# A change to a kernel

A Trainium2 kernel in Tile. Each change is traced through the code before it is run; then its result is given, and at the end why.

## The inputs

From the reference program:

~~~python
kernel_name = 'mk_adaln_ffn_d1_seqx_r2_f89b1b'
~~~

The reference program's inputs, by name, type and shape:

~~~text
x: float32 [8, 1024, 512]
cond_512: float32 [8, 256]
L0_cond_weight: float32 [512, 512]
L0_cond_bias: float32 [512]
L0_cond_affine_w: float32 [512, 256]
L0_cond_affine_b: float32 [512]
L0_ffn_router_w: float32 [64, 512]
L0_ffn_e_bias: float32 [64]
L0_ffn_gate_w: float32 [64, 512, 256]
L0_ffn_up_w: float32 [64, 512, 256]
L0_ffn_down_w: float32 [64, 256, 512]
L0_ffn_sh_gate_w: float32 [512, 1024]
L0_ffn_sh_up_w: float32 [512, 1024]
L0_ffn_sh_down_w: float32 [1024, 512]
~~~

## The kernel

This version passes the check below. Parts that the changes do not touch are left out, as marked.

~~~python
from contextlib import ExitStack
import numpy as np
import concourse.bacc as bacc
import concourse.bass as bass
import concourse.tile as tile
from concourse import mybir
from concourse._compat import with_exitstack
from concourse.bass_utils import run_bass_kernel_spmd
F32 = mybir.dt.float32
F32R = mybir.dt.float32r
I32 = mybir.dt.int32
AF = mybir.ActivationFunctionType
# ... lines 13 to 15 left out
PSUM = bass.MemoryType.PSUM
IOA = bass.IndirectOffsetOnAxis
P = 128
B, L, C = 8, 1024, 512
N = B * L
WD = 256
E, K, H, HS = 64, 8, 256, 1024
G, EPG, TG = 8, 8, 4
TT = 512
NT = N // TT
# ... lines 26 to 51 stand in the diff
    nc = tc.nc
    V, S, PE, GP, SP = nc.vector, nc.scalar, nc.tensor, nc.gpsimd, nc.sync
    def sub(o, a, b):
        V.tensor_tensor(o, a, b, ALU.subtract)
    def split(hi, lo, src):
        S.copy(hi, src)
        sub(lo, src, hi.bitcast(F32))
    y_d = nc.dram_tensor("y_d", [N + NTRASH, C], F32).ap()
    yT_d = nc.dram_tensor("yT_d", [NT, P, KC * TT], F32).ap()
    tab_d = nc.dram_tensor("tab_d", [P * NSB, 2], I32).ap()
    pp = ctx.enter_context(tc.tile_pool(name="pp", bufs=1, reuse_waits="tile"))
    cs = pp.tile([P, C_END], F32, name="cs")
    ident = cs[:, C_ID:C_ID + P]
    ones = cs[:, C_ONE:C_ONE + P]
    idr = pp.tile([P, P], F32R, name="idr")
    tokw = pp.tile([P, NSB, 2], I32, name="tokw")
    iexp = pp.tile([1, NE], I32, name="iexp")
# ... lines 69 to 75 stand in the diff
    hp = dctx.enter_context(tc.tile_pool(name="hp", bufs=2, reuse_waits="tile"))
    psg = dctx.enter_context(tc.tile_pool(name="psg", bufs=3, space=PSUM, reuse_waits="tile"))
    score = rp.tile([P, NB, E], F32, name="score")
    mask = rp.tile([P, E, NB], F32, name="mask")
    ebb = rp.tile([P, E], F32, name="ebb")
    guh, gul = {}, {}
    ys = {}
    hb = {}
    def gate_up(j, c):
        yh, yl = ys[j]
        pr = []
        for q in range(2):
            p_ = psg.tile([P, TT], F32, name="gu")
            n = 0
            for k in range(KC):
                for w_, y_ in ((guh[c], yh), (guh[c], yl), (gul[c], yh)):
                    PE.matmul(p_, lhsT=w_[:, q * KC + k], rhs=y_[k], start=n == 0, stop=n == 3 * KC - 1)
                    n += 1
            pr.append(p_)
        hb[j, c] = pr
    def hidden(j, c):
        pr = hb[j, c]
        h = hp.tile([P, TT], F32, name="h", bufs=1)
        hh = hp.tile([P, TT], F32R, name="hh")
        hl = hp.tile([P, TT], F32R, name="hl")
        S.activation(h, pr[0], AF.Silu)
        V.tensor_tensor(h, h, pr[1], ALU.mult)
        split(hh, hl, h)
        hb[j, c] = (hh, hl)
    gur = {}
    def fetch_gu(hc, stage, bufs):
        gur[hc] = stage.tile([P, 2 * KC, P], F32, name="gur", bufs=bufs)
        SP.dma_start(gur[hc], shgu[hc])
    def load_gu(hc):
        raw = gur.pop(hc)
        guh[hc] = sw_of(hc).tile([P, 2 * KC, P], F32R, name=f"guh{hc}")
        gul[hc] = sw_of(hc).tile([P, 2 * KC, P], F32R, name=f"gul{hc}")
        split(guh[hc], gul[hc], raw)
# ... lines 114 to 118 left out
    rank0 = rp.tile([P, NBC, G, G], F32, name="rank0")
    V.memset(rank0, 0.0)
    def route_mask(c):
        bs = slice(c * NBC, (c + 1) * NBC)
        sb = rp.tile([P, NBC, E], F32, name="sb")
        e1 = rp.tile([P, NBC, E], F32, name="e1")
        V.tensor_tensor(sb, score[:, bs], ebb.unsqueeze(1).to_broadcast([P, NBC, E]), ALU.add)
# ... lines 126 to 128 left out
        m1 = rp.tile([P, NG], F32, name="m1")
        m2 = rp.tile([P, NG], F32, name="m2")
        cn = rp.tile([P, NG], F32, name="cn")
        V.tensor_reduce(m1, s4, axis=AX.X, op=ALU.max)
        yield 1.3
        V.tensor_tensor(e4, s4, m1.unsqueeze(2).to_broadcast([P, NG, EPG]), ALU.is_equal)
        V.tensor_reduce(cn, e4, axis=AX.X, op=ALU.add)
        yield 1.3
        V.scalar_tensor_tensor(e4, e4, -BIG, s4, ALU.mult, ALU.add)
        V.tensor_reduce(m2, e4, axis=AX.X, op=ALU.max)
        yield 1.3
        V.tensor_scalar(cn, cn, 1.5, -BIG, ALU.is_lt, ALU.mult)
        V.tensor_tensor(cn, cn, m1, ALU.add)
        V.tensor_tensor(m2, m2, cn, ALU.max)
        V.tensor_tensor(m1, m1, m2, ALU.add)
        gs = m1.rearrange("p (b g) -> p b g", g=G)
        for g in range(G):
            if g:
                V.tensor_tensor(rank0[:, :, g, :g], gs[:, :, :g], gs[:, :, g:g + 1].to_broadcast([P, NBC, g]), ALU.is_ge)
            if g < G - 1:
                V.tensor_tensor(rank0[:, :, g, g + 1:], gs[:, :, g + 1:], gs[:, :, g:g + 1].to_broadcast([P, NBC, G - 1 - g]), ALU.is_gt)
            if g == 3:
                yield 0.8
        yield 0.8
        V.tensor_reduce(cn, rank0.rearrange("p b g j -> p (b g) j"), axis=AX.X, op=ALU.add)
        V.tensor_scalar(cn, cn, TG - 0.5, -BIG, ALU.is_gt, ALU.mult)
        yield 1
        V.tensor_tensor(s4, s4, cn.unsqueeze(2).to_broadcast([P, NG, EPG]), ALU.add)
        yield 0.7
        v8 = rp.tile([P, NBC, 8], F32, name="v8")
        for b in range(NBC):
            V.max(v8[:, b], sb[:, b])
            V.match_replace(e1[:, b], v8[:, b], sb[:, b], -2.0 * BIG)
            if b == NBC // 2:
                yield 1.2
        yield 1.2
        V.tensor_scalar(mask[:, :, bs].rearrange("p e b -> p b e"), e1, -1.5 * BIG, None, ALU.is_lt)
        yield 0.7
    with ExitStack() as actx:
        wa = actx.enter_context(tc.tile_pool(name="wa", bufs=1, reuse_waits="tile"))
        xa = actx.enter_context(tc.tile_pool(name="xa", bufs=2, reuse_waits="tile"))
        psa = actx.enter_context(tc.tile_pool(name="psa", bufs=1, space=PSUM, reuse_waits="tile"))
        xs, xhl, st = {}, {}, {}
        af = xa.tile([P, 2, C], F32, name="af", tag="yf")
        SP.dma_start(af, affT.rearrange("(k p) o -> p k o", p=P))
        cd = wa.tile([P, 2, B], F32, name="cd")
        S.dma_start(cd, condT.rearrange("(k p) b -> p k b", p=P))
        vc = wa.tile([P, 2, KC], F32, name="vc")
        S.dma_start(vc, vecs)
        wr = xa.tile([P, KC, C], F32, name="wr", tag="yf")
        wv = wT.rearrange("(k p) o -> k p o", p=P)
        def load_x(j):
            xs[j] = [xa.tile([P, TT], F32, name="xr", bufs=6) for _ in range(KC)]
            for k in range(KC):
                SP.dma_start(xs[j][k], xT[j, :, k * TT:(k + 1) * TT])
        xs[0] = [xa.tile([P, TT], F32, name="xr", bufs=6) for _ in range(KC)]
        for k in range(KC):
            SP.dma_start(wr[:, k], wv[k])
            S.dma_start(xs[0][k], xT[0, :, k * TT:(k + 1) * TT])
# ... lines 188 to 199 left out
        def styles():
            ps0 = []
            for m in range(KC):
                tag = "py" if m < KC - 1 else "psm"
                ps0.append(psa.tile([P, B], F32, name="ps0", tag=tag, bufs=3 if m < KC - 1 else 1))
# ... lines 205 to 220 left out
        def demodulation():
# ... lines 222 to 230 left out
            V.tensor_tensor(t0, t0, vv, ALU.mult)
            V.tensor_scalar(t0, t0, -0.5, 1.5, ALU.mult, ALU.add)
            V.tensor_tensor(dc, dc, t0, ALU.mult)
        z = xa.tile([P, C], F32, name="z", tag="yt")
        V.memset(z, 0.0)
        for r in range(NTRASH // P):
            SP.dma_start(y_d[N + r * P:N + (r + 1) * P], z)
            SP.dma_start(out[N + r * P:N + (r + 1) * P], z)
        def split_x(j, k):
# ... lines 240 to 242 left out
            h = xa.tile([P, TT], F32R, name="xh", bufs=6)
            l = xa.tile([P, TT], F32R, name="xl", bufs=6)
            S.activation(h, xs[j][k], AF.Copy, scale=sty[:, k, b:b + 1])
            V.scalar_tensor_tensor(l, xs[j][k], sty[:, k, b:b + 1], h.bitcast(F32), ALU.mult, ALU.subtract)
            xhl[j][0].append(h)
            xhl[j][1].append(l)
        pys = {}
        def cond(j, m, each=lambda k: None):
# ... lines 251 to 254 left out
            yh.append(yp.tile([P, TT], F32R, name="yh"))
            yl.append(yp.tile([P, TT], F32R, name="yl"))
            py = psa.tile([P, TT], F32, name="py", bufs=3)
            n = 0
            for k in range(KC):
                for w_, x_ in ((wh, hs), (wh, ls), (wl, hs)):
                    PE.matmul(py, lhsT=w_[:, k, m * P:(m + 1) * P], rhs=x_[k], start=n == 0, stop=n == 3 * KC - 1)
# ... lines 262 to 264 left out
        def cond_out(j, m):
            b = j * TT // L
            yf, yh, yl = st[j]
            py = pys.pop((j, m))
            S.activation(yf[:, m], py, AF.Identity, bias=vc[:, 0, m:m + 1], scale=dc[:, m, b:b + 1])
            V.tensor_scalar(yf[:, m], yf[:, m], 256.0, -256.0, ALU.min, ALU.max)
            S.copy(yh[m], yf[:, m])
        def cond_lo(j, m):
            yf, yh, yl = st[j]
            sub(yl[m], yf[:, m], yh[m].bitcast(F32))
            rows(j, m)
            if j < NT - 1:
                SP.dma_start(yT_d[j, :, m * TT:(m + 1) * TT], yf[:, m])
        lts = {}
        def logits(j):
# ... lines 280 to 282 left out
            for k in range(KC):
                for y_ in (yh, yl):
                    PE.matmul(plt, lhsT=rhl[:, k].rearrange("p a e -> p (a e)"), rhs=y_[k], start=n == 0, stop=n == 2 * KC - 1)
                    n += 1
            lts[j] = xa.tile([P, TT], F32, name="lt")
            S.copy(lts[j], plt)
        yts = {}
        def rows(j, m):
# ... lines 291 to 294 left out
            if m == KC - 1:
                for q in range(4):
                    SP.dma_start(
                        y_d[j * TT:(j + 1) * TT, q * P:(q + 1) * P].rearrange("(t a) c -> a t c", a=32),
                        yt[32 * q:32 * q + 32].rearrange("p t m b -> p t (m b)"),
                    )
        def scores(j):
            plg = psa.tile([P, 4, 2, E], F32, name="psm")
            for s in range(4):
                PE.transpose(plg[:, s].rearrange("p a e -> p (a e)"), lts[j][:, s * P:(s + 1) * P], ident)
            lg = xa.tile([P, 4, E], F32, name="lg")
            S.copy(lg, plg[:, :, 0])
            V.tensor_tensor(lg, lg, plg[:, :, 1], ALU.add)
            S.activation(score[:, 4 * j:4 * j + 4], lg, AF.Sigmoid)
            del st[j]
            del lts[j]
        with tc.manual_schedule(engines={ET.PE, ET.Activation, ET.DVE}):
            styles()
            for j in range(NT):
# ... lines 314 to 318 left out
                for m in range(KC):
                    if j == 0 and m == 0:
                        cond(0, 0, demod_sum)
                        cond(0, 1)
                        demodulation()
                    elif j or m > 1:
                        cond(j, m)
# ... lines 326 to 333 left out
                    logits(j - 1)
                if j == 0:
                    V.tensor_copy(idr, ident)
                    split(rhl[:, :, 0], rhl[:, :, 1], rr)
                if j in GUA:
                    load_gu(GUA.index(j))
            cond_lo(NT - 1, KC - 1)
            ys[NT - 1] = st[NT - 1][1:]
            gate_up(NT - 1, 0)
            scores(NT - 2)
# ... lines 344 to 497 stand in the diff
        psb = bctx.enter_context(tc.tile_pool(name="psb", bufs=1, space=PSUM, reuse_waits="tile"))
        sbt = rctx.enter_context(tc.tile_pool(name="sbt", bufs=1, side="right", reuse_waits="tile"))
        psr = rctx.enter_context(tc.tile_pool(name="psr", bufs=1, space=PSUM, side="right", reuse_waits="tile"))
        dnh, dnl = {}, {}
        def fetch_dn(hc):
            gur["d", hc] = xb.tile([P, C], F32, name="dnr", tag="gur")
            SP.dma_start(gur["d", hc], shdn[hc * P:(hc + 1) * P])
        def load_dn(hc):
            raw = gur.pop(("d", hc))
            dnh[hc] = pools["swb"].tile([P, C], F32R, name=f"dnh{hc}")
            dnl[hc] = pools["swb"].tile([P, C], F32R, name=f"dnl{hc}")
            split(dnh[hc], dnl[hc], raw)
        def route_slots():
            for c in range(NB // NBC):
                for cost in route_mask(c):
                    yield cost
            rt = sbt.tile([P, E], F32, name="rt")
            for a in range(0, E, 16):
# ... lines 516 to 595 stand in the diff
            for i, a in enumerate(range(0, E, 8)):
                sc = rp.tile([P, 8, NB], F32, name="sc", tag="sb")
                scf = sc.rearrange("p e b -> p (e b)")
                mk = mask[:, a:a + 8]
                V.tensor_tensor_scan(scf, ones[:, 0:1].to_broadcast([P, 8 * NB]), mk.rearrange("p e b -> p (e b)"), last, ALU.mult, ALU.add)
                V.tensor_copy(car[:, i:i + 1], scf[:, 8 * NB - 1:])
                last = car[:, i:i + 1]
# ... lines 603 to 613 stand in the diff
                bl = slice(c * 8, (c + 1) * 8)
                mv = mask[:, :, bl].rearrange("p e b -> p b e")
                p8 = sbt.tile([P, 8, 8], F32, name="p8")
                for b in range(8):
                    V.max(p8[:, b], mv[:, b])
                yield 1.1
                w8 = sbt.tile([P, 8, 8], F32, name="w8")
                for k in range(K):
                    q = rp.tile([P, 8, E], F32, name="q", tag="e1")
                    V.tensor_tensor(q, mv, p8[:, :, k:k + 1].to_broadcast([P, 8, E]), ALU.is_equal)
                    V.tensor_tensor(q, q, score[:, bl], ALU.mult)
                    V.tensor_reduce(w8[:, :, k:k + 1], q, axis=AX.X, op=ALU.add)
                    yield 1.9
                ws = sbt.tile([P, 8], F32, name="ws")
                V.tensor_reduce(ws, w8, axis=AX.X, op=ALU.add)
                V.tensor_scalar(ws, ws, 1.0e-20, None, ALU.add)
                V.reciprocal(ws, ws)
                tw = twa[:, c]
                V.tensor_tensor(tw[:, :, :, 1].bitcast(F32), w8, ws.unsqueeze(2).to_broadcast([P, 8, 8]), ALU.mult)
                GP.iota(tw[:, :, :, 0], pattern=[[P, 8], [0, 8]], base=c * 8 * P, channel_multiplier=1)
                V.tensor_scalar(p8, p8, -1.0, None, ALU.add)
                si = sbt.tile([P, 8, 8], I32, name="si")
                lo = sbt.tile([P, 8, 8], I32, name="lo")
                yield 1.7
                rr_ = sbt.tile([P, 8, 8], F32, name="rr_")
                r1 = sbt.tile([P, 8, 8], F32, name="r1")
                r2 = sbt.tile([P, 8, 8], F32, name="r2")
# ... lines 641 to 647 stand in the diff
                    V.tensor_scalar(o_, rr_, gp[:, b:b + 1], gs[:, b:b + 1], ALU.is_ge, ALU.mult)
                    if b < TBITS - 1:
                        V.tensor_tensor(r1, r1, r2, ALU.max)
                V.tensor_scalar(si, si, 7, None, ALU.logical_shift_right)
                V.tensor_tensor(si, si, r1, ALU.add)
                V.scalar_tensor_tensor(ad, lo, float(NSB), si, ALU.mult, ALU.add)
                yield 1.8
                for b in range(8):
                    for k in range(K):
                        i_ = GP.indirect_dma_start(tab_d, IOA(ad[:, b, k:k + 1], 0), tw[:, b, k], None)
                        i_ = getattr(i_, "ins", i_)
                        if c or b or k:
                            tc.declare_no_dep(i_, group="slots", reason="each slot is written once")
                        tc.add_to_no_dep_group("slots", i_)
                    yield 0
# ... lines 663 to 669 stand in the diff
        def fetch_y(j, k):
            gur["y", j, k] = xb.tile([P, TT], F32, name="yr", tag="gur")
            SP.dma_start(gur["y", j, k], yT_d[j, :, k * TT:(k + 1) * TT])
        def load_y(j, k):
            yh, yl = ys.setdefault(j, ([], []))
            yh.append(yp.tile([P, TT], F32R, name="yh"))
            yl.append(yp.tile([P, TT], F32R, name="yl"))
            split(yh[k], yl[k], gur.pop(("y", j, k)))
        acc = {}
        def down(j, c):
            hh, hl = hb.pop((j, c))
            if c == 0:
                acc[j] = [psb.tile([P, C], F32, name=f"po{s}") for s in range(4)]
            for s in range(4):
                ts = slice(s * P, (s + 1) * P)
                for n, (h_, w_) in enumerate(((hh, dnh), (hh, dnl), (hl, dnh))):
                    PE.matmul(acc[j][s], lhsT=h_[:, ts], rhs=w_[c], start=c == 0 and n == 0, stop=c == HC - 1 and n == 2)
        xn = {}
        def fetch_res(j):
            for s in range(4):
                r = j * TT + s * P
                xn[s] = xb.tile([P, C], F32, name="xn", bufs=4)
                SP.dma_start(xn[s], x[r:r + P])
        def finish(j):
            for s in range(4):
                r = j * TT + s * P
                V.tensor_tensor(xn[s], xn[s], acc[j][s], ALU.add)
                SP.dma_start(out[r:r + P], xn[s])
            del acc[j]
        with tc.manual_schedule(engines={ET.PE, ET.SP, ET.Activation, ET.DVE}):
            order = [NT - 1] + list(range(NT - 1))
            steps = [(j, c) for j in order for c in range(HC)]
            todo = []
            def fetch(f, g, *a):
                f(*a)
                todo.append((g, a))
            fetch(fetch_dn, load_dn, 0)
            for i, (j, c) in enumerate(steps):
                nxt = steps[i + HC][0] if i + HC < len(steps) else None
                if i:
                    gate_up(j, c)
                now, todo[:] = todo[:], []
                if c == HC - 1:
                    for g, a in now:
# ... lines 714 to 716 left out
                if c < HC - 1:
                    for g, a in now:
                        g(*a)
                if i == len(steps) - 3:
                    assert next(rgen, None) is None
                    rctx.close()
                    c0 = cctx.enter_context(tc.tile_pool(name="c0", bufs=1, side="right", reuse_waits="tile"))
                    psc0 = cctx.enter_context(tc.tile_pool(name="psc0", bufs=1, space=PSUM, side="right", reuse_waits="tile"))
                    allot(c0, kinds, FIRST)
                    allot(psc0, pkinds, dict(pt=1))
# ... lines 727 to 735 stand in the diff
                        finish(steps[i - 1][0])
                if i + 1 < HC:
                    fetch(fetch_dn, load_dn, i + 1)
                if i + len(GUA) < HC:
                    fetch(lambda hc: fetch_gu(hc, xb, 2), load_gu, i + len(GUA))
                if nxt is not None and c >= 4:
                    for k in ((0,), (1,), (2, 3), ())[c - 4]:
                        fetch(fetch_y, load_y, nxt, k)
# ... lines 744 to 752 stand in the diff
    dctx.close()
    with cctx:
        allot(cctx.enter_context(tc.tile_pool(name="cp", bufs=1, reuse_waits="tile")), kinds, None)
        allot(cctx.enter_context(tc.tile_pool(name="psc", bufs=1, space=PSUM, reuse_waits="tile")), pkinds, None)
# ... lines 757 to 772 stand in the diff
)
def _layout(i):
    f = {k: np.asarray(v) for k, v in i.items()}
    a = {}
    x2 = f["x"].reshape(N, C)
    a["x"] = x2
    a["xT"] = x2.reshape(NT, TT, KC, P).transpose(0, 3, 2, 1).reshape(NT, P, KC * TT)
    a["condT"] = f["cond_512"].T
    a["wT"] = f["L0_cond_weight"].T
    a["vecs"] = np.stack([f["L0_cond_bias"].reshape(KC, P).T, f["L0_cond_affine_b"].reshape(KC, P).T], 1)
# ... lines 783 to 785 left out
    gu_ = lambda w: w.reshape(E, KC, 4, 32, H).transpose(0, 1, 3, 2, 4).reshape(E, P, KC * H)
    dn_ = f["L0_ffn_down_w"].reshape(E, 2, P, C).transpose(0, 2, 1, 3).reshape(E, P, 2 * C)
    a["wexp"] = np.concatenate([gu_(f["L0_ffn_gate_w"]), gu_(f["L0_ffn_up_w"]), dn_], 2)
    gu = np.stack([f["L0_ffn_sh_gate_w"], f["L0_ffn_sh_up_w"]], 0)
# ... lines 790 to 792 left out
    return {k: np.ascontiguousarray(v) for k, v in a.items()}
def kernel(**inputs):
# ... lines 795 to 797 left out
    for name, shape in _SHAPES.items():
        assert arrays[name].shape == shape, (name, arrays[name].shape)
        args.append(nc.dram_tensor(f"in_{name}", shape, F32, kind="ExternalInput").ap())
    out = nc.dram_tensor("out_0", (N + NTRASH, C), F32, kind="ExternalOutput").ap()
# ... lines 802 to 804 left out
    return r.results[0]["out_0"][:N].reshape(B, L, C)
~~~

## The check

Each version is built for the chip and then run in the instruction-level simulator with its race detector on. The run must end, and the outputs must be finite and agree with the reference within bounds. A version can fail by a data race, a semaphore race, a deadlock, NaN or inf, wrong values, a read of memory that it has not written, or a refusal by the build. The simulator fills memory that was never written with NaN and refuses most reads of bytes that still belong to an earlier tile. Tile gives a tile its slot at its first write; tiles of one tag take their slots in the order in which the code first writes them, while other ready work may be reordered; a deadlock over slots is found when the kernel is built.

## Change 1, to the kernel above

~~~diff
--- before.py
+++ after.py
@@ -26,26 +26,28 @@
 NB = N // P
 KC = C // P
 HC = HS // P
-IT = 256
-NU = N * K // IT
-NX = E // 2
-NSB = (NU + NX) * 2
+QT = 512
+NU = N * K // QT
+NX = E // 4
+NSB = (NU + NX) * 4
 NH = E
-NF = NU - NH // 2
-NE = NH + NF + NX
-NTRASH = 2 * P
-TBITS = 5
+NP = E
+NF = NU - NH // 4 - NP // 2
+NE = NH + NP + NF + NX
+NTRASH = 4 * P
+TBITS = 4
 GROUPS = [(b, 1 << b) for b in range(TBITS - 1, -1, -1)] + [(TBITS, 1)]
 BIG = 1.0e30
 C_ID, C_TRI, C_CUM, C_ONE, C_IOTA = 0, 128, 256, 320, 448
-C_END = C_IOTA + NH + NF + 16
+C_GRP = C_IOTA + NH + NP + NF
+C_END = C_GRP + 8
 def _consts():
     c = np.zeros((P, C_END), np.float32)
     c[:, C_ID:C_ID + P] = np.eye(P)
     c[:, C_TRI:C_TRI + P] = np.triu(np.ones((P, P)), 1)
     c[:E, C_CUM:C_CUM + E] = np.triu(np.ones((E, E)))
     c[:, C_ONE:C_ONE + P] = 1.0
-    c[:, C_IOTA:C_END] = np.concatenate([np.arange(NH), NH + 2 * np.arange(NF), 2 * np.arange(16)])[None, :]
+    c[:, C_IOTA:C_END] = np.concatenate([np.arange(NH), NH + 2 * np.arange(NP), NH + 2 * NP + 4 * np.arange(NF), 4 * np.arange(8)])[None, :]
     return c
 @with_exitstack
 def body(ctx, tc, xT, x, condT, wT, vecs, affT, rwT, ebias, wexp, shgu, shdn, cst, out):
@@ -69,7 +71,7 @@
     tbit = pp.tile([P, 8], I32, name="tbit")
     dctx = ExitStack()
     rctx, cctx = ExitStack(), ExitStack()
-    FIRST = dict(xgm=6, wgm=2, wdm=3, dh=1, dl=1, gh=1, gl=1, xh=1, xl=1)
+    FIRST = dict(xg=2, wg=2, wd=2, gh=1, gl=1, xh=1, xl=1)
     sw = rctx.enter_context(tc.tile_pool(name="sw", bufs=1, side="right", reuse_waits="tile"))
     rp = rctx.enter_context(tc.tile_pool(name="rp", bufs=1, side="right", reuse_waits="tile"))
     yp = dctx.enter_context(tc.tile_pool(name="yp", bufs=6, reuse_waits="tile"))
@@ -344,154 +346,202 @@
             hidden(NT - 1, 0)
             logits(NT - 1)
             scores(NT - 1)
-    wg = {"main": [None] * 2, "tail": [None] * 2}
-    wd = {"main": [None] * 3, "tail": [None] * 3}
-    xg = {"main": [None] * 6, "tail": [None] * 4}
-    gh, gl, xh, xl, dh, dl, hh, hl = ([None] * 3 for _ in range(8))
-    pt, pg, pu, po, hf = ([None] * 2 for _ in range(5))
-    oc = [None] * 4
+    wg, wd, xg, gh, gl, xh, xl, dh, dl, hh, hl, hf, oc, pt, po = ([None] * 2 for _ in range(15))
+    pg = [None] * 4
     kinds = [
-        (wg["main"], [P, 2048], F32, "wgm"), (wd["main"], [P, 1024], F32, "wdm"), (xg["main"], [P, C], F32R, "xgm"),
-        (gh, [P, 2048], F32R, "gh"), (gl, [P, 2048], F32R, "gl"), (xh, [P, KC, IT], F32R, "xh"), (xl, [P, KC, IT], F32R, "xl"),
-        (dh, [P, 1024], F32R, "dh"), (dl, [P, 1024], F32R, "dl"), (hh, [P, 2, IT], F32R, "hh"), (hl, [P, 2, IT], F32R, "hl"),
-        (hf, [P, 2, IT], F32, "hf"), (oc, [P, C], F32, "oc"),
-        (wg["tail"], [P, 2048], F32, "wgt"), (wd["tail"], [P, 1024], F32, "wdt"), (xg["tail"], [P, C], F32R, "xgt"),
+        (wg, [P, 2048], F32, "wg"), (wd, [P, 1024], F32, "wd"), (xg, [P, 4, C], F32R, "xg"),
+        (gh, [P, 2048], F32R, "gh"), (gl, [P, 2048], F32R, "gl"), (xh, [P, KC, QT], F32R, "xh"), (xl, [P, KC, QT], F32R, "xl"),
+        (dh, [P, 1024], F32R, "dh"), (dl, [P, 1024], F32R, "dl"), (hh, [P, 2, QT], F32R, "hh"), (hl, [P, 2, QT], F32R, "hl"),
+        (hf, [P, QT], F32, "hf"), (oc, [P, 4, C], F32, "oc"),
     ]
-    pkinds = [
-        (pt, [P, KC, P], F32R, "pt"), (pg, [P, 2, IT], F32, "pg"), (pu, [P, 2, IT], F32, "pu"), (po, [P, C], F32, "po"),
-    ]
+    pkinds = [(pt, [P, KC, P], F32R, "pt"), (pg, [P, QT], F32, "pg"), (po, [P, C], F32, "po")]
     def allot(pool, kinds, most):
         for lst, shape, dt, name in kinds:
             for q in range(min(len(lst), most.get(name, len(lst)) if most else len(lst))):
                 if lst[q] is None and (not most or name in most):
                     lst[q] = pool.tile(shape, dt, name=f"{name}{q}")
     held = {}
+    bank = [0]
+    turn = {"now": [], "before": []}
+    def behind():
+        turn["before"], turn["now"] = turn["now"] or turn["before"], []
+    def queued(i_):
+        i_ = getattr(i_, "ins", i_)
+        for p in turn["before"]:
+            tc.add_manual_dep(i_, p.name, mybir.DependencyInfo(mybir.DependencyClass.NoSync, mybir.DependencyReason.DATA), reason="the order of GpSimd's transfers")
+        turn["now"].append(i_)
+        return i_
+    def next_pg():
+        bank[0] += 1
+        return pg[bank[0] % 4]
     class Unit:
-        def __init__(self, unit, block, nb, rings, seq, turn, a, b):
-            self.unit, self.block, self.nb, self.t = unit, block, nb, rings
-            self.seq, self.turn, self.a, self.b = seq, turn, a, b
-            self.q = seq % 2
-            self.loaded, self.ready = "", False
-        def x(self, s):
-            r = xg[self.t]
-            return r[(2 * self.turn + s) % len(r)]
-    def load(u, when=None, parts="gdx"):
-        u.loaded += parts
+        def __init__(self, unit, block, nb, q):
+            self.unit, self.block, self.nb, self.q = unit, block, nb, q % 2
+            self.loaded, self.ready = False, False
+    def load(u, when=None):
+        u.loaded = True
         e = SP.value_load(iexp[0:1, u.unit:u.unit + 1], min_val=0, max_val=E - 1)
-        for a, ws in enumerate((wg[u.t], wd[u.t])):
-            if "gd"[a] not in parts:
-                continue
-            q = u.turn % len(ws)
-            src = wexp[bass.ds(e, 1), :, 2048 * a:2048 + 1024 * a].rearrange("a p f -> p (a f)")
-            c, had = when, held.pop((u.t, a, q), None)
-            if when is None:
-                c = None if had is None else e != had
-                held[u.t, a, q] = e
+        had = held.pop(u.q, None)
+        c = when
+        if when is None:
+            c = None if had is None else e != had
+            held[u.q] = e
+        for dst, lo, n in ((wg[u.q], 0, 2048), (wd[u.q], 2048, 1024)):
+            src = wexp[bass.ds(e, 1), :, lo:lo + n].rearrange("a p f -> p (a f)")
             if c is None:
-                SP.dma_start(ws[q], src)
+                SP.dma_start(dst, src)
             else:
-                SP.dma_start(ws[q], src, cond=c)
-        for s in range(u.nb if "x" in parts else 0):
-            GP.indirect_dma_start(u.x(s).bitcast(F32), None, y_d, IOA(tokw[:, u.block + s, 0:1], 0))
-    def prep_x(u, s, p_):
+                SP.dma_start(dst, src, cond=c)
+        behind()
+        for s in range(u.nb):
+            queued(GP.indirect_dma_start(xg[u.q][:, s].bitcast(F32), None, y_d, IOA(tokw[:, u.block + s, 0:1], 0)))
+    def turn_x(u, s):
         for k in range(KC):
-            PE.transpose(p_[:, k], u.x(s)[:, k * P:(k + 1) * P], idr)
+            PE.transpose(pt[s % 2][:, k], xg[u.q][:, s, k * P:(k + 1) * P], idr)
+    def prep_x(u, s):
+        p_ = pt[s % 2]
         sl = slice(s * P, (s + 1) * P)
-        S.copy(xh[u.a][:, :, sl], p_.bitcast(F32))
-        sub(xl[u.a][:, :, sl], p_.bitcast(F32), xh[u.a][:, :, sl].bitcast(F32))
-    def prep_w(u):
-        w_, h_, l_ = wg[u.t][u.turn % 2], gh[u.a], gl[u.a]
-        for c in range(0, 2048, 1024):
-            split(h_[:, c:c + 1024], l_[:, c:c + 1024], w_[:, c:c + 1024])
-    def gate_up_c(u, between):
-        h, g_, u_ = hf[u.q], pg[u.q], pu[u.q]
-        if u.nb == 1:
-            n = 0
-            for k in range(KC):
-                for x_, w_ in ((xh, gh), (xl, gh), (xh, gl)):
-                    wv = w_[u.a].rearrange("p (o k h) -> p k o h", o=2, k=KC)
-                    PE.matmul(g_, lhsT=x_[u.a][:, k, :P], rhs=wv[:, k], start=n == 0, stop=n == 3 * KC - 1)
-                    n += 1
-                if k == 1:
-                    between()
-            split(dh[u.b], dl[u.b], wd[u.t][u.turn % 3])
-            S.activation(h[:, 0], g_[:, 0], AF.Silu)
-            V.tensor_tensor(h[:, 0], h[:, 0], g_[:, 1], ALU.mult)
-            return
-        for o, p_ in ((0, g_), (1024, u_)):
+        S.copy(xh[u.q][:, :, sl], p_.bitcast(F32))
+        sub(xl[u.q][:, :, sl], p_.bitcast(F32), xh[u.q][:, :, sl].bitcast(F32))
+    def prep_w(u, c):
+        sl = slice(c * 1024, (c + 1) * 1024)
+        split(gh[u.q][:, sl], gl[u.q][:, sl], wg[u.q][:, sl])
+    def prep_d(u):
+        split(dh[u.q], dl[u.q], wd[u.q])
+    def part(u, o, m, out):
+        n, w = 0, u.nb * P
+        for k in range(KC):
+            c = 1024 * o + k * H + m * P
+            for w_, x_ in ((gh, xh), (gh, xl), (gl, xh)):
+                PE.matmul(out, lhsT=w_[u.q][:, c:c + P], rhs=x_[u.q][:, k, :w], start=n == 0, stop=n == 3 * KC - 1)
+                n += 1
+    def half(u, i, out):
+        n = 0
+        for k in (0, 1) if i == 0 else (2, 3):
+            for x_, w_ in ((xh, gh), (xl, gh), (xh, gl)):
+                wv = w_[u.q].rearrange("p (o k h) -> p k o h", o=2, k=KC)
+                PE.matmul(out.rearrange("p (o h) -> p o h", o=2), lhsT=x_[u.q][:, k, :P], rhs=wv[:, k], start=n == 0 and i == 0, stop=n == 5 and i == 1)
+                n += 1
+    def gate_up_c(u):
+        if u.nb == 4:
             for m in range(2):
-                n = 0
-                for k in range(KC):
-                    c = o + k * H + m * P
-                    for w_, x_ in ((gh, xh), (gh, xl), (gl, xh)):
-                        PE.matmul(p_[:, m], lhsT=w_[u.a][:, c:c + P], rhs=x_[u.a][:, k], start=n == 0, stop=n == 3 * KC - 1)
-                        n += 1
-            if o == 0:
-                between()
-        split(dh[u.b], dl[u.b], wd[u.t][u.turn % 3])
-        S.activation(h, g_, AF.Silu)
-        V.tensor_tensor(h, h, u_, ALU.mult)
-        split(hh[u.b], hl[u.b], h)
+                g_, u_ = next_pg(), next_pg()
+                h = hf[m]
+                part(u, 0, m, g_)
+                yield None
+                part(u, 1, m, u_)
+                def first(g_=g_, u_=u_, h=h):
+                    S.activation(h, g_, AF.Silu)
+                    V.tensor_tensor(h, h, u_, ALU.mult)
+                def second(h=h, m=m):
+                    split(hh[u.q][:, m], hl[u.q][:, m], h)
+                yield first, second
+        elif u.nb == 2:
+            g_, u_ = next_pg(), next_pg()
+            h = hf[u.q]
+            for o, p_ in ((0, g_), (1, u_)):
+                for m in range(2):
+                    part(u, o, m, p_[:, m * 256:(m + 1) * 256])
+                    if o == 0 and m == 1:
+                        yield lambda: S.activation(h, g_, AF.Silu), lambda: None
+                    elif m == 0:
+                        yield None
+            def second():
+                o_ = [a[u.q][:, :, :256] for a in (hh, hl)]
+                split(*o_, h.rearrange("p (m s) -> p m s", m=2))
+            yield lambda: V.tensor_tensor(h, h, u_, ALU.mult), second
+        else:
+            p_ = next_pg()
+            h = hf[u.q]
+            half(u, 0, p_)
+            yield None
+            half(u, 1, p_)
+            def first():
+                S.activation(h[:, :256], p_[:, :256], AF.Silu)
+                V.tensor_tensor(h[:, :256], h[:, :256], p_[:, 256:], ALU.mult)
+            yield first, lambda: None
     def turn_h(u):
-        h, p_ = hf[u.q], pu[u.q]
+        p_ = next_pg()
         for m in range(2):
-            PE.transpose(p_[:, m, :P], h[:, 0, m * P:(m + 1) * P], ident)
-        split(hh[u.b][:, :, :P], hl[u.b][:, :, :P], p_[:, :, :P])
+            PE.transpose(p_[:, m * P:(m + 1) * P], hf[u.q][:, m * P:(m + 1) * P], ident)
+        split(hh[u.q][:, :, :P], hl[u.q][:, :, :P], p_[:, :2 * P].rearrange("p (m s) -> p m s", m=2))
     def down_c(u):
-        prev = None
+        prev = []
+        behind()
         for s in range(u.nb):
-            p_ = po[(u.seq + s) % 2]
+            p_ = po[s % 2]
             n = 0
             for k in range(2):
                 for h_, w_ in ((hh, dh), (hh, dl), (hl, dh)):
-                    PE.matmul(p_, lhsT=h_[u.b][:, k, s * P:(s + 1) * P], rhs=w_[u.b][:, k * C:(k + 1) * C], start=n == 0, stop=n == 5)
+                    PE.matmul(p_, lhsT=h_[u.q][:, k, s * P:(s + 1) * P], rhs=w_[u.q][:, k * C:(k + 1) * C], start=n == 0, stop=n == 5)
                     n += 1
-            ob = oc[(2 * u.seq + s) % 4]
-            wgt = tokw[:, u.block + s, 1:2].bitcast(F32)
-            S.mul(ob, p_, wgt)
-            i_ = GP.indirect_dma_start(out, IOA(tokw[:, u.block + s, 0:1], 0), ob, None, compute_op=ALU.add)
-            i_ = getattr(i_, "ins", i_)
-            if s:
-                tc.declare_no_dep(i_, prev, reason="an item's rows differ")
-            prev = i_
+            S.mul(oc[u.q][:, s], p_, tokw[:, u.block + s, 1:2].bitcast(F32))
+            i_ = queued(GP.indirect_dma_start(out, IOA(tokw[:, u.block + s, 0:1], 0), oc[u.q][:, s], None, compute_op=ALU.add))
+            for p in prev:
+                tc.declare_no_dep(i_, p, reason="a unit's rows differ")
+            prev.append(i_)
     def step(j, units):
         last = units[j - 1] if j >= 1 else None
-        def between():
-            if last is not None and last.nb == 1:
+        cur = units[j] if 0 <= j < len(units) else None
+        nxt = units[j + 1] if 0 <= j + 1 < len(units) else None
+        for u in units[max(j + 1, 0):j + 3]:
+            if not u.loaded:
+                load(u)
+        todo = []
+        if nxt is not None and not nxt.ready:
+            todo = list(range(nxt.nb))
+        turned = last is None or last.nb > 1
+        turns, w = len(todo), 0
+        def turn_more(n):
+            got = [todo.pop(0) for _ in range(min(n, len(todo)))]
+            for s in got:
+                turn_x(nxt, s)
+            return got
+        ask = 1 if cur is None or cur.nb > 1 else 2
+        for i, after in enumerate(gate_up_c(cur) if cur is not None else ()):
+            got = turn_more(ask)
+            if not turned:
                 turn_h(last)
-        for u in units[max(j + 1, 0):j + 3]:
-            rest = "".join(q for q in "gdx" if q not in u.loaded)
-            if rest:
-                load(u, None, rest)
-        if 0 <= j + 1 < len(units) and not units[j + 1].ready:
-            for s in range(units[j + 1].nb):
-                prep_x(units[j + 1], s, pt[(units[j + 1].seq + s) % 2])
-            prep_w(units[j + 1])
-        if 0 <= j < len(units):
-            gate_up_c(units[j], between)
-        else:
-            between()
+                turned = True
+            if after is None:
+                for s in got:
+                    prep_x(nxt, s)
+                if i == 2:
+                    prep_d(cur)
+                continue
+            after[0]()
+            for s in got:
+                prep_x(nxt, s)
+            after[1]()
+            if cur.nb == 1:
+                prep_d(cur)
+            if nxt is not None and not nxt.ready:
+                for c in range(w, w + 1 if cur.nb > 1 else 2):
+                    prep_w(nxt, c)
+                w += 1
+        while todo:
+            for s in turn_more(2):
+                prep_x(nxt, s)
+        if cur is None and nxt is not None and not nxt.ready:
+            for c in range(2):
+                prep_w(nxt, c)
+        if not turned:
+            turn_h(last)
         if last is not None:
             down_c(last)
-    units, nh, nf = [], 0, 0
-    for i in range(NH + NF):
-        if i % 9 in (6, 8):
-            units.append(Unit(nh, nh, 1, "tail", i, nh, i % 3, i % 3))
-            nh += 1
-        else:
-            units.append(Unit(NH + nf, NH + 2 * nf, 2, "main", i, nf, i % 3, i % 3))
-            nf += 1
-    groups, r, turn = {}, 0, 0
-    for n, (b, size) in enumerate(GROUPS):
-        j = 9 * (9 + 4 * n) + 2
-        fa = [q for q in range(3) if q != (j + 1) % 3]
-        fb = [q for q in range(3) if q != j % 3]
-        groups[j] = (b, [
-            Unit(NH + NF + r + q, 2 * (NU + r + q), 2, "tail", j + 1 + q, turn + q, fa[q % 2], fb[q % 2])
-            for q in range(size)
-        ])
+    units, count = [], [0, 0, 0]
+    for i in range(NH + NP + NF):
+        kind = (2, 0, 1, 2, 0, 1, 2, 0, 1, 2, 0, 1, 2)[i % 13]
+        n = count[kind]
+        count[kind] += 1
+        units.append((
+            lambda: Unit(n, n, 1, i), lambda: Unit(NH + n, NH + 2 * n, 2, i), lambda: Unit(NH + NP + n, NH + 2 * NP + 4 * n, 4, i),
+        )[kind]())
+    assert count == [NH, NP, NF]
+    groups, r = [], 0
+    for b, size in GROUPS:
+        groups.append((b, [Unit(NH + NP + NF + r + q, 4 * (NU + r + q), 4, q) for q in range(size)]))
         r += size
-        turn += size
     with ExitStack() as bctx:
         pools["swb"] = bctx.enter_context(tc.tile_pool(name="swb", bufs=1, reuse_waits="tile"))
         xb = bctx.enter_context(tc.tile_pool(name="xb", bufs=2, reuse_waits="tile"))
@@ -516,80 +566,92 @@
                 V.tensor_reduce(rt[:, a:a + 16], mask[:, a:a + 16], axis=AX.X, op=ALU.add)
                 yield 1.1
             ps = psr.tile([P, 512], F32, name="ps")
-            ecnt = sbt.tile([E, 8], F32, name="ecnt")
+            ecnt = sbt.tile([E, 12], F32, name="ecnt")
             eci = sbt.tile([E, 4], I32, name="eci")
             PE.matmul(ps[:E, 0:1], lhsT=rt, rhs=ones[:, 0:1], start=True, stop=True)
             V.tensor_scalar(ecnt[:, 0:1], ps[:E, 0:1], float(P - 1), None, ALU.add)
             V.tensor_copy(eci[:, 0:1], ecnt[:, 0:1])
             V.tensor_scalar(eci[:, 0:1], eci[:, 0:1], 7, None, ALU.logical_shift_right)
-            V.tensor_scalar(eci[:, 1:2], eci[:, 0:1], 1, None, ALU.logical_shift_right)
-            V.tensor_scalar(eci[:, 2:3], eci[:, 0:1], 1, None, ALU.bitwise_and)
-            V.tensor_copy(ecnt[:, 1:3], eci[:, 1:3])
-            yield 1.5
-            PE.matmul(ps[:E, 1:3], lhsT=cs[:E, C_CUM:C_CUM + E], rhs=ecnt[:, 1:3], start=True, stop=True)
-            PE.matmul(ps[:, 3:5], lhsT=ones[:E], rhs=ecnt[:, 1:3], start=True, stop=True)
-            V.tensor_copy(ecnt[:, 3:5], ps[:E, 1:3])
-            ti = sbt.tile([P, 4], I32, name="ti")
+            V.tensor_scalar(eci[:, 1:2], eci[:, 0:1], 2, None, ALU.logical_shift_right)
+            V.tensor_scalar(eci[:, 2:3], eci[:, 0:1], 1, 1, ALU.logical_shift_right, ALU.bitwise_and)
+            V.tensor_scalar(eci[:, 3:4], eci[:, 0:1], 1, None, ALU.bitwise_and)
+            V.tensor_copy(ecnt[:, 1:4], eci[:, 1:4])
+            yield 1.7
+            PE.matmul(ps[:E, 1:4], lhsT=cs[:E, C_CUM:C_CUM + E], rhs=ecnt[:, 1:4], start=True, stop=True)
+            PE.matmul(ps[:, 4:7], lhsT=ones[:E], rhs=ecnt[:, 1:4], start=True, stop=True)
+            ti = sbt.tile([P, 8], I32, name="ti")
             tf = sbt.tile([P, 4], F32, name="tf")
             tb = sbt.tile([P, 2, 8], I32, name="tb")
             gp = sbt.tile([P, 8], F32, name="gp")
             gs = sbt.tile([P, 8], F32, name="gs")
-            V.tensor_scalar(ti[:, 0:1], ps[:, 4:5], 1.0, None, ALU.add)
+            V.tensor_scalar(ti[:, 0:1], ps[:, 6:7], 1.0, None, ALU.add)
             V.tensor_scalar(ti[:, 1:2], ti[:, 0:1], 1, None, ALU.logical_shift_right)
             V.tensor_copy(tf[:, 0:1], ti[:, 1:2])
-            V.tensor_scalar(ti[:, 2:3], ps[:, 3:4], tf[:, 0:1], float(-NU), ALU.add, ALU.add)
-            V.tensor_scalar(tbit[:, TBITS:TBITS + 1], ti[:, 2:3], TBITS, None, ALU.logical_shift_right)
-            V.tensor_tensor(ti[:, 3:4], ti[:, 2:3], tbit[:, TBITS:TBITS + 1], ALU.subtract)
-            yield 1.2
+            V.tensor_scalar(ti[:, 2:3], ps[:, 5:6], tf[:, 0:1], 1.0, ALU.add, ALU.add)
+            V.tensor_scalar(ti[:, 3:4], ti[:, 2:3], 1, None, ALU.logical_shift_right)
+            V.tensor_copy(tf[:, 1:2], ti[:, 3:4])
+            V.tensor_scalar(ti[:, 4:5], ps[:, 4:5], tf[:, 1:2], float(-NU), ALU.add, ALU.add)
+            V.tensor_scalar(tbit[:, TBITS:TBITS + 1], ti[:, 4:5], TBITS, None, ALU.logical_shift_right)
+            V.tensor_tensor(ti[:, 5:6], ti[:, 4:5], tbit[:, TBITS:TBITS + 1], ALU.subtract)
+            yield 1.8
             off = 0
             for b in range(TBITS - 1, -1, -1):
-                V.tensor_scalar(tbit[:, b:b + 1], ti[:, 3:4], b, 1, ALU.logical_shift_right, ALU.bitwise_and)
-                V.tensor_scalar(tb[:, 0, b:b + 1], ti[:, 3:4], b + 1, b + 1, ALU.logical_shift_right, ALU.logical_shift_left)
-                V.tensor_scalar(tb[:, 1, b:b + 1], tb[:, 0, b:b + 1], -2.0, 2.0 * off, ALU.mult, ALU.add)
+                V.tensor_scalar(tbit[:, b:b + 1], ti[:, 5:6], b, 1, ALU.logical_shift_right, ALU.bitwise_and)
+                V.tensor_scalar(tb[:, 0, b:b + 1], ti[:, 5:6], b + 1, b + 1, ALU.logical_shift_right, ALU.logical_shift_left)
+                V.tensor_scalar(tb[:, 1, b:b + 1], tb[:, 0, b:b + 1], -4.0, 4.0 * off, ALU.mult, ALU.add)
                 off += 1 << b
             yield 1.5
             V.tensor_copy(gp[:, :TBITS], tb[:, 0, :TBITS])
             V.memset(gp[:, TBITS:TBITS + 1], float(off))
             V.tensor_tensor(gs[:, :TBITS], tb[:, 1, :TBITS], tbit[:, :TBITS], ALU.mult)
-            V.tensor_scalar(ecnt[:, 5:6], ecnt[:, 3:4], tf[:E, 0:1], 2.0, ALU.add, ALU.mult)
+            V.tensor_scalar(ecnt[:, 4:5], ps[:E, 1:2], tf[:E, 1:2], 4.0, ALU.add, ALU.mult)
+            V.tensor_scalar(ecnt[:, 5:6], ps[:E, 2:3], tf[:E, 0:1], 2.0, ALU.add, ALU.mult)
+            V.tensor_copy(ecnt[:, 6:7], ps[:E, 3:4])
             g2 = sbt.tile([E, 8], F32, name="g2")
             ex = sbt.tile([E, NX], F32, name="ex")
-            V.tensor_scalar(g2[:, :TBITS + 1], gp[:E, :TBITS + 1], 2.0, 2.0 * NU, ALU.mult, ALU.add)
+            V.tensor_scalar(g2[:, :TBITS + 1], gp[:E, :TBITS + 1], 4.0, 4.0 * NU, ALU.mult, ALU.add)
             off = 0
             for b, n in GROUPS:
-                V.tensor_scalar(ex[:, off:off + n], cs[:E, C_END - 16:C_END - 16 + n], g2[:, b:b + 1], None, ALU.add)
+                V.tensor_scalar(ex[:, off:off + n], cs[:E, C_GRP:C_GRP + n], g2[:, b:b + 1], None, ALU.add)
                 off += n
-            yield 1.5
+            yield 1.8
             ic = sbt.tile([E, NE], F32, name="ic")
-            for o, blk in ((0, cs[:E, C_IOTA:C_END - 16]), (NH + NF, ex)):
+            for o, blk in ((0, cs[:E, C_IOTA:C_GRP]), (NE - NX, ex)):
                 q = ic[:, o:o + blk.shape[-1]]
                 V.tensor_scalar(q, blk, ecnt[:, 4:5], None, ALU.is_ge)
                 V.scalar_tensor_tensor(q, blk, ecnt[:, 5:6], q, ALU.is_ge, ALU.add)
+                V.scalar_tensor_tensor(q, blk, ecnt[:, 6:7], q, ALU.is_ge, ALU.add)
             PE.matmul(ps[:1, 192:192 + NE], lhsT=ones[:E, 0:1], rhs=ic, start=True, stop=True)
-            dg = sbt.tile([E, 3, E], F32, name="dg")
-            e6 = sbt.tile([E, 4], F32, name="e6")
-            V.tensor_scalar(e6[:, 1:2], ecnt[:, 5:6], float(P), None, ALU.mult)
-            V.scalar_tensor_tensor(e6[:, 0:1], ecnt[:, 1:2], -float(IT), e6[:, 1:2], ALU.mult, ALU.add)
-            V.tensor_tensor(e6[:, 2:3], ecnt[:, 4:5], ecnt[:, 2:3], ALU.subtract)
+            dg = sbt.tile([E, 5, E], F32, name="dg")
+            e6 = sbt.tile([E, 8], F32, name="e6")
+            V.tensor_scalar(e6[:, 1:2], ecnt[:, 4:5], float(P), None, ALU.mult)
+            V.scalar_tensor_tensor(e6[:, 0:1], ecnt[:, 1:2], -float(QT), e6[:, 1:2], ALU.mult, ALU.add)
+            V.scalar_tensor_tensor(e6[:, 2:3], ecnt[:, 2:3], -2.0, ecnt[:, 5:6], ALU.mult, ALU.add)
             V.scalar_tensor_tensor(e6[:, 2:3], e6[:, 2:3], float(P), e6[:, 1:2], ALU.mult, ALU.subtract)
-            yield 1.8
-            for q in range(3):
+            V.scalar_tensor_tensor(e6[:, 3:4], ecnt[:, 2:3], 2.0 * P, e6[:, 1:2], ALU.mult, ALU.add)
+            V.tensor_tensor(e6[:, 4:5], ecnt[:, 6:7], ecnt[:, 3:4], ALU.subtract)
+            V.tensor_tensor(e6[:, 4:5], e6[:, 4:5], ecnt[:, 5:6], ALU.subtract)
+            V.tensor_scalar(e6[:, 4:5], e6[:, 4:5], float(P), None, ALU.mult)
+            yield 2.0
+            for q in range(5):
                 V.tensor_scalar(dg[:, q], ident[:E, :E], e6[:, q:q + 1], None, ALU.mult)
             ie = sbt.tile([1, 2, NE], F32, name="ie")
             V.tensor_scalar(ie[:, 0], ps[:1, 192:192 + NE], E - 0.5, -float(E), ALU.is_gt, ALU.mult)
             V.tensor_tensor(ie[:, 1], ie[:, 0], ps[:1, 192:192 + NE], ALU.add)
+            V.tensor_scalar(ie[:, 0], ie[:, 1], E - 0.5, -float(E), ALU.is_gt, ALU.mult)
+            V.tensor_tensor(ie[:, 1], ie[:, 0], ie[:, 1], ALU.add)
             V.tensor_scalar(iexp, ie[:, 1], float(E - 1), None, ALU.min)
             PE.matmul(ps[:, 64:128], lhsT=cs[:, C_TRI:C_TRI + P], rhs=rt, start=True, stop=True)
-            PE.matmul(ps[:, 192:192 + 3 * E], lhsT=ones[:E], rhs=dg.rearrange("p a e -> p (a e)"), start=True, stop=True)
-            yield 2.0
+            PE.matmul(ps[:, 192:192 + 5 * E], lhsT=ones[:E], rhs=dg.rearrange("p a e -> p (a e)"), start=True, stop=True)
+            yield 2.5
             bs = sbt.tile([P, E], F32, name="bs")
             ec = sbt.tile([P, E], F32, name="ec")
-            odd = sbt.tile([P, 2, E], F32, name="odd")
+            odd = sbt.tile([P, 4, E], F32, name="odd")
             V.tensor_tensor_scan(ec, ones[:, 0:1].to_broadcast([P, E]), rt, 0.0, ALU.mult, ALU.add)
             V.tensor_tensor(bs, rt, ec, ALU.subtract)
             V.tensor_tensor(bs, bs, ps[:, 64:128], ALU.add)
             V.tensor_tensor(bs, bs, ps[:, 192:192 + E], ALU.add)
-            V.tensor_copy(odd, ps[:, 192 + E:192 + 3 * E].rearrange("p (a e) -> p a e", e=E))
+            V.tensor_copy(odd, ps[:, 192 + E:192 + 5 * E].rearrange("p (a e) -> p a e", e=E))
             yield 1.3
             last = 0.0
             car = sbt.tile([P, 8], F32, name="car")
@@ -603,11 +665,15 @@
                 V.tensor_tensor(sc, sc, bs[:, a:a + 8].unsqueeze(2).to_broadcast([P, 8, NB]), ALU.add)
                 yield 1.9
                 dd = rp.tile([P, 8, NB], F32, name="dd", tag="e1")
-                V.tensor_tensor(dd, sc, odd[:, 0, a:a + 8].unsqueeze(2).to_broadcast([P, 8, NB]), ALU.is_gt)
-                V.tensor_tensor(dd, dd, odd[:, 1, a:a + 8].unsqueeze(2).to_broadcast([P, 8, NB]), ALU.mult)
+                d2 = rp.tile([P, 8, NB], F32, name="d2")
+                for d_, o_ in ((dd, 0), (d2, 2)):
+                    V.tensor_tensor(d_, sc, odd[:, o_, a:a + 8].unsqueeze(2).to_broadcast([P, 8, NB]), ALU.is_gt)
+                    V.tensor_tensor(d_, d_, odd[:, o_ + 1, a:a + 8].unsqueeze(2).to_broadcast([P, 8, NB]), ALU.mult)
+                    yield 1.4
+                V.tensor_tensor(dd, dd, d2, ALU.add)
                 V.tensor_tensor(sc, sc, dd, ALU.add)
                 V.tensor_tensor(mk, mk, sc, ALU.mult)
-                yield 1.9
+                yield 2.1
             twa = tokw[:, :N * K // P].rearrange("p (c b k) w -> p c b k w", b=8, k=K)
             ada = sbt.tile([P, NB // 8, 8, K], I32, name="ada")
             for c in range(NB // 8):
@@ -641,7 +707,7 @@
                 ad = ada[:, c]
                 V.tensor_copy(si, p8)
                 V.tensor_scalar(lo, si, P - 1, None, ALU.bitwise_and)
-                V.tensor_scalar(ad, si, 8, None, ALU.logical_shift_right)
+                V.tensor_scalar(ad, si, 9, None, ALU.logical_shift_right)
                 V.tensor_scalar(rr_, ad, float(-NU), None, ALU.add)
                 for b in range(TBITS - 1, -1, -1):
                     o_ = r1 if b == TBITS - 1 else r2
@@ -663,7 +729,7 @@
             GP.dma_start(tokw, tab_d.rearrange("(p s) w -> p s w", p=P))
             yield 0
         tini = tokw
-        GP.iota(tini[:, :, 0].rearrange("p (s two) -> p s two", two=2), pattern=[[0, NSB // 2], [P, 2]], base=N, channel_multiplier=1)
+        GP.iota(tini[:, :, 0].rearrange("p (s four) -> p s four", four=4), pattern=[[0, NSB // 4], [P, 4]], base=N, channel_multiplier=1)
         GP.memset(tini[:, :, 1], 0)
         SP.dma_start(tab_d.rearrange("(p s) w -> p s w", p=P), tini)
         rgen = route_slots()
@@ -727,9 +793,11 @@
                     load(units[0])
                     load(units[1])
                 if i == len(steps) - 2:
-                    prep_w(units[0])
+                    prep_w(units[0], 0)
+                    prep_w(units[0], 1)
                 if i == len(steps) - 1:
-                    prep_x(units[0], 0, pt[0])
+                    turn_x(units[0], 0)
+                    prep_x(units[0], 0)
                 if i:
                     down(*steps[i - 1])
                     if c == 0:
@@ -744,9 +812,8 @@
                 if c == HC - 1:
                     fetch_res(j)
                 spent = 0.0
-                while i and spent < 2.0:
+                while i and spent < 3.6:
                     spent += next(rgen, 9.0)
-            prep_x(units[0], 1, pt[0])
             units[0].ready = True
             down(*steps[-1])
             finish(NT - 2)
@@ -757,16 +824,15 @@
         with tc.manual_schedule(engines={ET.PE, ET.SP, ET.Activation, ET.DVE}):
             bits = [nc.values_load(tbit[0:1, b:b + 1], min_val=0, max_val=1) for b in range(TBITS + 1)]
             for j in range(-1, len(units) + 1):
-                for b, tail in [groups[j + 2]] if j + 2 in groups else []:
-                    for it in tail[:2]:
-                        load(it, bits[b] > 0)
                 step(j, units)
-                for b, tail in [groups[j]] if j in groups else []:
-                    with tc.If(bits[b] > 0):
-                        for q in range(-1, len(tail) + 1):
-                            step(q, tail)
-                    for q in [q for q in held if q[0] == "tail"]:
-                        del held[q]
+            for b, tail in groups:
+                held.clear()
+                load(tail[0], bits[b] > 0)
+                turn["now"], turn["before"] = [], []
+                with tc.If(bits[b] > 0):
+                    for q in range(-1, len(tail) + 1):
+                        step(q, tail)
+                turn["now"], turn["before"] = [], []
 _SHAPES = dict(
     xT=(NT, P, KC * TT), x=(N, C), condT=(WD, B), wT=(C, C), vecs=(P, 2, KC), affT=(WD, C), rwT=(C, E),
     ebias=(1, E), wexp=(E, P, 3072), shgu=(HC, P, 2 * KC * P), shdn=(HS, C), cst=(P, C_END),
~~~

### Trace

1. Hunks in order.
- Constants: `QT = 512`, NU = 65536/512 = 128, NX = 16, NSB = 576, NH = NP = 64, NF = 128−16−32 = 80, NE = 224, NTRASH = 512, TBITS = 4, `C_END = C_GRP + 8`.
- `FIRST`: early tiles xg0/1, wg0/1, wd0/1, gh0, gl0, xh0, xl0 in `c0`.
- Unit machinery: all rings have 2 entries, `pg` has 4; `xg` is [P,4,C]; units of 1, 2, 4 blocks; `turn_x`/`prep_x` split; NoSync edges among GpSimd DMAs; `next_pg`.
- Routing counts: three classes, `ecnt` [E,12], `dg` 5 rows, `odd` 4 rows, `ps` columns.
- Slot offsets: new tile `d2` in `rp`.
- `ad` shift 8 → 9; trash iota by four.
- Phase B tail: `prep_w` in halves, `turn_x(units[0], 0)`, `prep_x(units[0], 0)`; the later `prep_x(units[0], 1, pt[0])` is removed, `units[0].ready = True` stays.
- Phase C: the conditional groups move after the main loop.

2. Constants. Main blocks: 64 + 128 + 320 = 512 = 4·NU. The pattern has 5 quads, 4 singles and 4 pairs per 13; 208/13 = 16 gives [64, 64, 80], so the assert holds. GROUPS sizes 8+4+2+1+1 = 16 = NX; the largest is 8, matching `4 * np.arange(8)`. Trash rows N + 128·s + p reach N+511, inside `NTRASH`.

3. PSUM. `ps[:1, 192:192 + NE]` ends at 416; `ps[:, 192:192 + 5 * E]` ends at 512, one bank. `ie` reads 192:416 before the second matmul overwrites it, ordered by the tile's access history. Each matmul into `ps` is start-and-stop, so nothing accumulates across a cleared bit. Phase C: pt 2 + pg 4 + po 2 = 8 banks, each tile 2048 bytes; `pt0` sits in `psc0`, 7 in `psc`. For pairs, `part` writes `p_[:, 0:256]` as a complete group, then `[256:512]` with a new start. The Trainium skill, "PSUM — Partial Sum Buffer", states that a first matmul clears bits and leaves data, so the finished half survives.

4. SBUF in phase C, KiB per partition: wg 16, wd 8, xg 16, gh 16, gl 16, xh 16, xl 16, dh 8, dl 8, hh 8, hl 8, hf 4, oc 16 = 156. `pp` adds cs (664·4 = 2656 bytes), idr 512, tokw 4608, iexp 896: under 9 KiB. That fits. `c0` is 16+16+8+8+8+8+8 = 72 KiB against 12+16+12+4+4+8+8+4+4 = 72 before, so phase B does not grow there. `d2` adds 2 KiB to `rp`; the phase A and B totals cannot be formed from the printed lines.

5. Who fills `xh[0]`, `xl[0]` for `units[0]`? i = 0 gives `kind = 2`, so `Unit(NH + NP + n, NH + 2 * NP + 4 * n, 4, i)` = unit 128, block 192, nb = 4, q = 0.
- `load(units[0])` gathers `for s in range(u.nb)`, all four blocks of `xg[0]`.
- At `i == len(steps) - 2`, `prep_w(units[0], 0)` and `prep_w(units[0], 1)` fill `gh[0]`, `gl[0]` in full.
- At `i == len(steps) - 1`, `turn_x(units[0], 0)` and `prep_x(units[0], 0)` run with `sl = slice(0, 128)`: columns 0:128 of each k only.
- After the loop the hunk shows the removed line followed directly by `units[0].ready = True`. The old code prepared s = 0 and s = 1 of a two-block unit. The new code prepares one block of four.

6. Does `step` supply blocks 1 to 3? `step(-1, units)`: `last` None, `cur` None, `nxt = units[0]`. `if nxt is not None and not nxt.ready: todo = list(range(nxt.nb))` is skipped because `ready` is True, so `todo` is empty, the `for` runs over `()`, `while todo` does nothing and the `prep_w` branch is skipped. `step(0, units)`: `cur = units[0]`, `nxt = units[1]` with q = 1; its `prep_x` writes `xh[1]`, `xl[1]`. No printed line writes `xh[0][:, :, 128:512]`, and the stretch from `load(units[0])` to `finish(NT - 2)` is printed by the diff and the kernel together.

7. First read. `gate_up_c(units[0])`, nb = 4, m = 0: `part(u, 0, 0, g_)` sets `w = u.nb * P` = 512 and issues `rhs=x_[u.q][:, k, :w]`. The first matmul reads `xh[0][:, 0, 0:512]`; columns 128:512 were not written under that name. `xh0` lives in `c0`, opened on `side="right"` straight after `rctx.close()`, the side that held `sw`, `rp` and `sbt`. Those bytes still belong to earlier tiles wherever the ranges overlap, and the simulator refuses such a read. This happens on every schedule. Were the read let through, wrong values would flow through `hf`, `hh` and `oc` into `out`: block 193 onward holds real tokens when quads exist.

8. Rings in steady state. In step j, `load(units[j+2])` writes `wg`, `wd`, `xg` of parity j. `xg[q]` and `wg[q]` of unit j were consumed in step j−1. `wd[q]` is different: `prep_d(cur)` reads `wd[cur.q]` during step j, after `load(units[j+2])` at the top of the step has written the same tile. In step −1, `units[0:2]` are loaded already; step 0 loads `units[2]` (q = 0) before `prep_d(units[0])` at i == 2. Program order makes the split read unit 2's down weights, a wrong value whenever the two experts differ. The old ring had three entries. For pairs the yields run None, tuple, None, tuple, so `i == 2` does reach `prep_d`. This fault shows only in the output, after step 7.

9. `prep_d(cur)` writes `dh[cur.q]`, while `down_c(last)` reads the other parity. `turn_more(ask)` returns at most two blocks, on `pt[0]` and `pt[1]`, each copied out before reuse. `hf[m]` of a quad against `turn_h(last)`: the turn is issued at i = 0, and `first` writes `hf[0]` at i = 1.

10. Scatter-adds into `out`. `declare_no_dep` covers only rows within one unit; across units the dependency on `out` remains. The NoSync edges point from later GpSimd DMAs to earlier ones in program order, so they add no cycle, and `turn` is emptied around each `tc.If`. Trash rows differ per s inside an aligned quad, and pairs start at even blocks.

11. Routing operands. The new vector ops take at most one PSUM tensor input; `tf` scalars are fp32 in SBUF; `ecnt[:, 4:7]` is written before `ic` reads it; `ti` columns 0 to 5 are written in order; `e6[:, 0:5]` is written before `dg`. With three indicators the sum in `ie` reaches 2E plus the expert, which the second subtraction of E folds back. `ad` is `si >> 9`, a quad index, consistent with `gp` in units and `gs` at four blocks each.

12. Ranking. No printed line breaks a build rule. The read of `xh[0]` columns 128:512 in step 7 is certain and is the first instruction of phase C's matmuls; it comes before the stale `wd` of step 8, which could only show as wrong values at the end. The region was used by the closed right-side pools, so a refused read is expected. The forecast is failure by a read of memory not written under the tile's name.

Verdict before the run: it reads memory that it has not written, or goes out of bounds (chance of passing: 3 in 100).

### Result

The version read memory that it had not written, or went out of bounds.

~~~text
RuntimeError: Attempt to read data for sbuf tensor xh0_11454 (id: 1308) accessed memory that's potentially conflicting with
  - guh1_580 (line 113, id: 116)
~~~

## Trying a fix

Steps 5 to 7 found it: the refused tile `xh0` is `xh[0]`, whose columns 128:512 still belong to `guh1`. Blocks 1 to 3 need `turn_x` and `prep_x` where `pt[1]` exists. Step 8's early overwrite of `wd` is mended too, by loading after `prep_d(cur)`.

~~~diff
--- before.py
+++ after.py
@@ -485,7 +485,4 @@
         cur = units[j] if 0 <= j < len(units) else None
         nxt = units[j + 1] if 0 <= j + 1 < len(units) else None
-        for u in units[max(j + 1, 0):j + 3]:
-            if not u.loaded:
-                load(u)
         todo = []
         if nxt is not None and not nxt.ready:
@@ -528,4 +525,7 @@
         if not turned:
             turn_h(last)
+        for u in units[max(j + 1, 0):j + 3]:
+            if not u.loaded:
+                load(u)
         if last is not None:
             down_c(last)
@@ -824,4 +824,7 @@
         with tc.manual_schedule(engines={ET.PE, ET.SP, ET.Activation, ET.DVE}):
             bits = [nc.values_load(tbit[0:1, b:b + 1], min_val=0, max_val=1) for b in range(TBITS + 1)]
+            for s in range(1, units[0].nb):
+                turn_x(units[0], s)
+                prep_x(units[0], s)
             for j in range(-1, len(units) + 1):
                 step(j, units)
~~~

All 512 columns of `xh[0]` and `xl[0]` are written before `part` reads them, and `xg[0]` is refilled only in step 0. Each `nxt` was loaded one step earlier or ahead of the loop, so moving the loads keeps it supplied, and `wd` is split before its refill. The gathers still precede the scatters of `down_c`. No tile grows. The risk is a further fault in the conditional groups or the routing that the refused read hid. Chance of passing: 77 in 100.

The patched version passed the check.

The run confirms that the two edits together pass; it was not run on a chip, and neither edit was tested alone. The patch cures both faults. The try says columns 128:512 of `xh[0]` "still belong to `guh1`"; the message shows only an overlap, and `guh1` is 4 KiB per partition against the 6 KiB of those columns. Given up: blocks 1 to 3 of the first unit are prepared only in phase C, where the code before the change prepared block 1 of its two-block unit in phase B; and the loads of `wg`, `wd` and `xg` now stand after the gate and up work of each step instead of at its top.

## Why change 1 failed

The rule is the check's: the simulator refuses most reads of bytes that still belong to an earlier tile, this matmul's read of `xh[0]` among them. Before the change, `prep_x(units[0], 1, pt[0])` completed a two-block unit. By the code a chip would be harmed: stale bytes of earlier tiles would enter as activations for blocks 193 to 195 and be added into `out`. For `wd` the rule is program order: a split written after a refill reads the refill; three entries in the old ring kept them apart.

The trace in hindsight. Steps 5 to 7 decided it. Step 7 inferred that `xh0` overlaps tiles of the closed right-side pools; the message confirms an overlap with an earlier tile, whose pool comes from `sw_of`, a definition left out. Step 4 left the phase A and B space totals open; the build accepted them, since the run reached the simulator. Step 8's stale `wd` follows from program order; no run showed it, since the refused read stopped the first one and the patched version mends both faults at once.

To carry over. When a change resizes or reorders the units of a software pipeline whose first unit is prepared by hand and flagged ready, count the blocks that the prologue writes against the width that the first consumer reads. When it shortens a ring, check that each refill stands after the last read of the entry.
